# Normalised-Laplacian graph propagation feeding a gated Mamba block, eight batches

A Trainium2 kernel in raw Bass, and a series of changes to it. Each change is traced through the code, then its result is given.

A prologue symmetrises the adjacency matrix, scales it into a Laplacian and stores it as fp16 high and low halves, while the first batch's node features are loaded into `xhat` and normalised. Then `every_step` runs a software pipeline over 8 batches of 4 column groups: graph propagation (`gn`), in-projection and convolution (`ap`), the chunked state-space scan (`bk`), and output (`tl`) each work on a different group in one step. TensorE accumulates 48 `laplacian` products per group into `p_gn`. VectorE, ScalarE and GpSimd share the normalisations, the exponentials and the scan operands, and the sync engine issues the DMAs. Every engine has its own instruction stream, so order comes from counting semaphores whose expected values are computed from the group index.

## The inputs

The reference program's inputs, by name, type and shape:

~~~text
x: float32 [8, 2048, 128]
adj: float32 [2048, 2048]
L0_gnn_W: float32 [128, 128]
L0_ffn_W_in: float32 [128, 644]
L0_ffn_conv_w: float32 [384, 4]
L0_ffn_conv_b: float32 [384]
L0_ffn_dt_bias: float32 [4]
L0_ffn_A_log: float32 [4]
L0_ffn_D: float32 [4]
L0_ffn_norm_w: float32 [256]
L0_ffn_W_out: float32 [256, 128]
L0_ffn_W_lin: float32 [128, 128]
L0_ffn_b_lin: float32 [128]
~~~

## The kernel

This version passes the check below. Parts that the changes do not touch are left out, as marked.

~~~python
import concourse.bass as bass
from concourse import mybir
from contextlib import ExitStack
F32 = mybir.dt.float32
F16 = mybir.dt.float16
BF16 = mybir.dt.bfloat16
ACT = mybir.ActivationFunctionType
ALU = mybir.AluOpType
P = 128
B, N, F = 8, 2048, 128
KT = N // P
GC = 4
GT = GC * P
NQ = N // GT
G_ALL = B * NQ
H, HD, DS = 4, 64, 64
DI = H * HD
TAPS = 4
EPS = 1e-5
L_SCALE = 4096.0
X_SCALE = 1024.0
ATANH = [2.0000000078777487, 0.6666631593508168, 0.4002485372344133, 0.2796141883517147, 0.2817465726146668]
DT_OPS = 10
def over(ap, axis, n):
    a = ap.unsqueeze(axis)
    shape = list(a.shape)
    shape[axis] = n
    return a.to_broadcast(shape)
def gnn_mamba(nc, x, adj, gnn_W, W_in, conv_w, conv_b, dt_bias, A_log, D, norm_w, W_out, W_lin, b_lin, out):
    with ExitStack() as ctx:
        def sb(name, shape, dt=F32):
            return ctx.enter_context(nc.sbuf_tensor(name, shape, dt))
        def sem(name):
            return ctx.enter_context(nc.semaphore(name))
        lap = sb("lap", [P, KT * N])
        S_ = lap[:, :].rearrange("p (k n) -> p k n", k=KT)
        L_ = lap[:, :].bitcast(F16).rearrange("p (k q t n) -> p k q t n", k=KT, q=NQ, t=2)
# ... lines 38 to 47 left out
        CC = sb("CC", [P, GT])
        Lx = sb("Lx", [P, 2, H, P])
        CE = sb("CE", [P, 2, 2, P])
# ... lines 51 to 98 left out
        RING = len(ring)
        LAG = 3
# ... lines 101 to 106 left out
        bank = [ctx.enter_context(nc.psum_tensor(f"bank{i}", [P, 512], F32)) for i in range(8)]
# ... lines 108 to 132 left out
        t_mm, xnT_done = sem("t_mm"), sem("xnT_done")
        dt_mm, v_done, nab_done, e_done = sem("dt_mm"), sem("v_done"), sem("nab_done"), sem("e_done")
        chain, dA_done = sem("chain"), sem("dA_done")
        cum_mm, cum_done = sem("cum_mm"), sem("cum_done")
        split, parts_done, parts_mm, cumT_done = sem("split"), sem("parts_done"), sem("parts_mm"), sem("cumT_done")
        ip_mm, ip_free = sem("ip_mm"), sem("ip_free")
        raw_done, tap3_done, tap, conv_done, silu_done = sem("raw_done"), sem("tap3_done"), sem("tap"), sem("conv_done"), sem("silu_done")
        cc_in = sem("cc_in")
        g_mm, diff_mm, e_mm, mid_mm = sem("g_mm"), sem("diff_mm"), sem("e_mm"), sem("mid_mm")
        e_exp, drop_done, l_exp, gm_done = sem("e_exp"), sem("drop_done"), sem("l_exp"), sem("gm_done")
        dcy_done, dce_done, ce_done, xdd_done = sem("dcy_done"), sem("dce_done"), sem("ce_done"), sem("xdd_done")
        st_zero, xdt_done, m_done, yst_done = sem("st_zero"), sem("xdt_done"), sem("m_done"), sem("yst_done")
        gate_done, sq_done, sqs_done, ss_mm, ss_done = sem("gate_done"), sem("sq_done"), sem("sqs_done"), sem("ss_mm"), sem("ss_done")
        rms_done, out_mm, out_done = sem("rms_done"), sem("out_mm"), sem("out_done")
        stored = [sem("stored0"), sem("stored1")]
        def wait(eng, s, value):
            if isinstance(value, int) and value <= 0:
                return
            eng.wait_ge(s, value)
        def wait_apart(eng, s, value):
            wait(eng, s, value)
            if not isinstance(value, int):
                eng.sem_inc(unread, 1)
        def every_step(eng, step):
            for q in range(NQ):
                step(0, q, True, q >= 1, q >= 2, q >= 3)
            with eng.Fori(1, B - 1) as b:
                for q in range(NQ):
                    step(b, q, True, True, True, True)
            for q in range(NQ):
                step(B - 1, q, True, True, True, True)
            for q in range(3):
                step(B, q, False, q < 1, q < 2, True)
# ... lines 166 to 174 left out
        def dve_upper(k, q):
            return q >= 2 and k % 2 == 1
        def items_to(kind, m):
            return sum(it[0] == kind for it in bank_items[:m])
        def strip_end(j):
            return 1 + max(m for m, it in enumerate(bank_items) if it[1] == j)
# ... lines 181 to 183 left out
        def sum_index(j, i0):
            return items_to("sum", bank_items.index(("sum", j, i0, min(4, j - i0))))
        def upper_row(k, q):
            return S_[:, k, max(k, 4 * q) * P:(q + 1) * GT]
        l_items = [(k, q) for q in range(NQ) for k in range(KT)]
        def on_pool(m):
            return m % 3 != 0 if m < KT else m % 6 != 0
        def low_halves(m):
            return sum(not on_pool(i) for i in range(m)), sum(on_pool(i) for i in range(m))
        def fill(b, q, slot):
            if isinstance(b, int) and b == 0 and q == 0:
                return (KT, 2 * KT) if slot == 0 else (0, 0)
            if isinstance(b, int) and b == 0 and q == 1:
                return 2 * KT + 8 * slot, 2 * KT + 8 * slot + 8
            return 0, 0
# ... lines 199 to 206 left out
        def _(sp):
            a_rows = adj.rearrange("(k p) n -> k p n", p=P)
            for k in range(KT):
                sp.dma_start(S_[:, k, :], a_rows[k]).then_inc(adj_in[k], 16)
                if k == 3:
                    small = [
                        (w_in[:, :], W_in), (w_gnn[:, :], gnn_W), (wl, W_lin),
                        (wo, W_out.rearrange("(j c) k -> c j k", c=P)),
                        (cw[:, :, :], conv_w.rearrange("(j c) k -> c j k", c=P)),
                        (cb_[:, :], conv_b.rearrange("(j c) -> c j", c=P)),
                        (nwc[:, :], norm_w.rearrange("(j c) -> c j", c=P)),
                        (dtb[:, :], dt_bias.partition_broadcast(P)),
                        (aexp[:, :], A_log.partition_broadcast(P)),
                        (blin[:, :], b_lin.partition_broadcast(P)),
                    ]
                    for hh in range(2):
                        small.append((dcol[hh * HD:(hh + 1) * HD, :],
                                      D.rearrange("(j h) -> h j", h=2)[hh].partition_broadcast(HD)))
                    for dst, src in small:
                        sp.dma_start(dst, src, allow_slow_non_contiguous=True).then_inc(w_landed, 16)
                if k in (1, 2, 5, 6):
                    q = (1, 2, 5, 6).index(k)
                    if q >= 2:
                        sp.wait_ge(xh_in[q % 2], 16)
                    sp.dma_start(xhat[:, q * GC:(q + 1) * GC, :], x_tiles(x, 0, q)).then_inc(xh_in[q % 2], 16)
            def step(b, q, gn, ap, bk, tl):
                s = b * NQ + q
                if gn:
                    wait(sp, stored[q % 2], 16 * of_parity(b, q, 4))
                    sp.dma_start(x1[:, q, :, :], x_tiles(x, b, q)).then_inc(x_in[q % 2], 16)
                    if not isinstance(b, int) or b < B - 1:
                        sp.wait_ge(lo_done, 4 * b + 4)
                        sp.wait_ge(hi_done, 4 * b + 4)
                        sp.dma_start(xhat[:, q * GC:(q + 1) * GC, :],
                                     x_tiles(x, b + 1, q)).then_inc(xh_in[q % 2], 16)
                if tl:
                    bt, qt = b_and_q(b, q, 3)
                    sp.wait_ge(out_done, s - 2)
                    sp.dma_start(x_tiles(out, bt, qt), x1[:, qt, :, :]).then_inc(stored[qt % 2], 16)
                if ap:
                    g, pr = s - 1, (q - 1) % 2
                    wait_apart(sp, silu_done, 5 * g + 1)
                    wait(sp, ce_done, 4 * g)
                    wait(sp, g_mm, 4 * g)
                    for hh in range(2):
                        sp.dma_start(CC[hh * DS:(hh + 1) * DS, :], xs[DS:2 * DS, pr, 2, :]).then_inc(cc_in, 16)
            every_step(sp, step)
            sp.wait_ge(stored[0], 16 * G_ALL // 2)
            sp.wait_ge(stored[1], 16 * G_ALL // 2)
        @block.gpsimd
        def _(pool):
# ... lines 258 to 264 left out
            g_.memset(ones, 1.0).then_inc(zeroed, 1)
            pool.wait_ge(zeroed, 1)
            g_.affine_select(out=ident[:, :], in_=ident[:, :], compare_op=ALU.not_equal, fill=1.0, base=0,
                             pattern=[[-1, P]], channel_multiplier=1).then_inc(zeroed, 1)
            g_.affine_select(out=upper[:, :], in_=upper[:, :], compare_op=ALU.is_ge, fill=0.0, base=0,
                             pattern=[[1, P]], channel_multiplier=-1)
            for part in range(3):
                g_.affine_select(out=pick[:, :, :], in_=pick[:, :, :], compare_op=ALU.not_equal, fill=-1.0,
                                 base=-16 * part, pattern=[[-1, 16], [0, HD]], channel_multiplier=1).then_inc(zeroed, 1)
                pool.wait_ge(zeroed, 3 + part)
            g_.tensor_copy(identb[:, :], ident[:, :])
            g_.memset(xdtb[:, :, :], 0.0)
            g_.memset(state[:, :, :, :], 0.0).then_inc(consts_pool, 1)
            def rstd1(n):
                wait_apart(pool, mv1_done, n + 1)
                wait_apart(pool, xh_done, n)
                g_.tensor_scalar(rs1[:, :], mv1[:, :, 1], EPS, None, ALU.add).then_inc(rs1_var, 1)
                pool.wait_ge(rs1_var, n + 1)
                g_.tensor_tensor(rs1[:, :], rs1[:, :], half[:, 0:GC], ALU.pow).then_inc(rs1_done, 1)
            for n in range(NQ):
                rstd1(n)
            pool.wait_ge(rsum_done, 1)
            g_.tensor_scalar(msk[:, :], rsum[:, :], 0.0, None, ALU.is_gt).then_inc(cinv_done, 1)
            g_.tensor_scalar(cinv[:, :], rsum[:, :], 1e-37, None, ALU.max).then_inc(cinv_done, 1)
            pool.wait_ge(cinv_done, 2)
            g_.tensor_tensor(cinv[:, :], cinv[:, :], half[:, :], ALU.pow).then_inc(cinv_done, 1)
            pool.wait_ge(cinv_done, 3)
            g_.tensor_tensor(cinv[:, :], cinv[:, :], msk[:, :], ALU.mult).then_inc(cinv_done, 1)
            pool.wait_ge(cinv_done, 4)
            g_.tensor_scalar(negc[:, :], cinv[:, :], -L_SCALE, None, ALU.mult).then_inc(cinv_done, 1)
            def lap_lo(m0, m1):
                for m in range(m0, m1):
                    if on_pool(m):
                        k, q = l_items[m]
                        pool.wait_ge(lhi_done, m + 1)
                        g_.tensor_tensor(L_[:, k, q, 1, :], ring[m % RING], L_[:, k, q, 0, :],
                                         ALU.subtract).then_inc(llo_pool, 1)
            lap_lo(0, KT)
            def chunk_decay_and_ce(h, c):
                cb = c % 2
                pool.wait_ge(e_exp, 4 * h + c + 1)
                wait_apart(pool, yst_done, 4 * h + c - 1)
                g_.tensor_copy(dce[:, cb, :], CE[:, cb, :, P - 1]).then_inc(dce_done, 1)
                if c == 0:
                    pool.wait_ge(cc_in, 32 * h + 32)
                pool.wait_ge(dce_done, 4 * h + c + 1)
                g_.tensor_tensor(CE[:, cb, :, :], CE[:, cb, :, :],
                                 over(CC[:, c * P:(c + 1) * P], 1, 2), ALU.mult).then_inc(ce_done, 1)
            def chunk_xdd(h, c):
                cb = c % 2
                pool.wait_ge(xdt_done, 4 * h + c + 1)
                pool.wait_ge(dcy_done, 4 * h + c + 1)
                wait(pool, mid_mm, 4 * h + c - 1)
                g_.tensor_tensor(xdd[:, cb, :, :, :].rearrange("p h j d -> p j h d"),
                                 xdtp[:, cb, :, 0:HD].rearrange("p (j h) d -> p j h d", h=2),
                                 over(dcy[:, cb, :].rearrange("p (j h) -> p j h", h=2), 3, HD),
                                 ALU.mult).then_inc(xdd_done, 1)
            def split_cum(g, pr):
                pool.wait_ge(cum_done, g + 1)
                wait_apart(pool, parts_mm, g)
                cum_g = cum[:, pr, :]
                g_.tensor_copy(parts[:, 0, :], cum_g).then_inc(split, 1)
# ... lines 327 to 332 left out
            def step(b, q, gn, ap, bk, tl):
                s = b * NQ + q
                g, h, t = s - 1, s - 2, s - 3
                pa, pb = (q - 1) % 2, q % 2
                last = isinstance(b, int) and b >= B - 1
                if gn and not ap:
                    lap_lo(*fill(b, q, 0))
                    lap_lo(*fill(b, q, 1))
                if bk:
                    chunk_decay_and_ce(h, 0)
                if tl:
                    pool.wait_ge(ss_done, t + 1)
                    wait(pool, out_done, t)
                    g_.tensor_tensor(rms[:, :], ssm[:, :], half[:, 0:GC], ALU.pow).then_inc(rms_done, 1)
                if ap:
                    wait_apart(pool, mv2_done, g + 1)
                    g_.tensor_scalar(rs2[:, :], mv2[:, :, 1], EPS, None, ALU.add).then_inc(rs2_var, 1)
                    pool.wait_ge(rs2_var, g + 1)
                    g_.tensor_tensor(rs2[:, :], rs2[:, :], half[:, 0:GC], ALU.pow).then_inc(rs2_done, 1)
                if bk:
                    chunk_xdd(h, 0)
                elif ap:
                    lap_lo(*fill(b, q, 0))
                if bk:
                    chunk_decay_and_ce(h, 1)
                    chunk_xdd(h, 1)
                if ap:
                    qa = (q - 1) % 4
                    pool.wait_ge(xn_done, g + 1)
                    g_.tensor_tensor(x1[:, qa, :, :], x1[:, qa, :, :], over(blin[:, :], 1, GC),
                                     ALU.add).then_inc(xb_done, 1)
                if ap and not bk:
                    lap_lo(*fill(b, q, 1))
                    lap_lo(*fill(b, q, 2))
                if gn and not last:
                    rstd1(s + NQ)
                if bk:
                    chunk_decay_and_ce(h, 2)
                    chunk_xdd(h, 2)
                if ap and not bk:
                    lap_lo(*fill(b, q, 3))
                if ap:
                    split_cum(g, pa)
                if bk:
                    chunk_decay_and_ce(h, 3)
                    chunk_xdd(h, 3)
                    pool.wait_ge(sq_done, h + 1)
                    g_.tensor_tensor(ysq[:, 0, :], ysq[:, 0, :], ysq[:, 1, :], ALU.add).then_inc(sqs_done, 1)
            every_step(pool, step)
        @block.scalar
        def _(act):
            a_ = nc.scalar
            act.wait_ge(w_landed, 16 * 12)
            a_.activation(aexp[:, :], aexp[:, :], ACT.Exp).then_inc(aexp_done, 1)
            def split_hi(kk, count):
                act.wait_ge(xh_done, count)
                a_.activation(lnx[:, 4 * kk:4 * kk + 4, 0, :], xhat[:, 4 * kk:4 * kk + 4, :],
                              ACT.Copy, scale=X_SCALE).then_inc(hi_done, 1)
            for m, (kind, j, i0, n) in enumerate(bank_items):
                if kind == "mirror":
# ... lines 393 to 396 left out
                if m + 1 == strip_end(j):
                    if j in (6, 8, 10, 12):
                        split_hi((j - 6) // 2, (j - 6) // 2 + 1)
                    if j == KT - 1:
                        act.wait_ge(wot_mm, 1)
                        a_.activation(woT, p_front[:, 0:2 * P].rearrange("p (j c) -> p j c", j=2),
                                      ACT.Copy).then_inc(wot_done, 1)
                    act.wait_ge(sym_add, items_to("sum", m + 1))
                    act.wait_ge(sym_mm, m + 1)
# ... lines 406 to 409 left out
            def lap_hi(m0, m1):
                for m in range(m0, m1):
                    k, q = l_items[m]
                    act.wait_ge(lt_done, m + 1)
                    if k // 4 == q:
                        act.wait_ge(ld_done, k + 1)
                    a_.activation(L_[:, k, q, 0, :], ring[m % RING], ACT.Copy).then_inc(lhi_done, 1)
            lap_hi(0, KT)
            def exps(h, c, pr):
                cb = c % 2
                wait(act, mid_mm, 4 * h + c - 1)
                act.wait_ge(e_mm, 4 * h + c + 1)
                act.wait_ge(diff_mm, 4 * h + c + 1)
                act.wait_ge(cum_done, h + 1)
                for hh in range(H):
                    last = a_.activation(Lx[:, cb, hh, :], p_diff[:, hh * P:(hh + 1) * P], ACT.Relu,
                                         bias=cum[:, pr, c * H + hh:c * H + hh + 1])
                last.then_inc(drop_done, 1)
                a_.activation(CE[:, cb, :, :], p_e[:, 0:2 * P].rearrange("p (j l) -> p j l", j=2),
                              ACT.Exp, scale=-1.0).then_inc(e_exp, 1)
                act.wait_ge(drop_done, 4 * h + c + 1)
                a_.activation(Lx[:, cb, :, :], Lx[:, cb, :, :], ACT.Exp, scale=-1.0).then_inc(l_exp, 1)
            def conv_in(g, i, j, pr, first):
                n = 3 * g + i
                buf = (pr + i) % 2
                wait(act, conv_done, n - 1)
                if i == 0:
                    wait(act, ss_mm, g - 1)
                    wait(act, out_mm, g - 1)
                wait(act, ip_free, 3 * (g - 1) + i + 1)
                a_.activation(xraw[:, buf, 0:3], zero3[:, 0:3] if first else halo[:, 1 - pr, j, :], ACT.Copy)
                act.wait_ge(ip_mm, 5 * g + i + 1)
                a_.activation(xraw[:, buf, 3:3 + GT], p_ip[:, :], ACT.Copy).then_inc(raw_done, 1)
                a_.activation(halo[:, pr, j, :], p_ip[:, GT - 3:GT], ACT.Copy).then_inc(ip_free, 1)
                act.wait_ge(raw_done, n + 1)
                a_.activation(xs[:, pr, j, :], xraw[:, buf, 3:3 + GT], ACT.Identity, bias=cb_[:, j:j + 1],
                              scale=cw[:, j, 3:4]).then_inc(tap3_done, 1)
            def step(b, q, gn, ap, bk, tl):
                s = b * NQ + q
                g, h, t = s - 1, s - 2, s - 3
                pa, pb = (q - 1) % 2, q % 2
                last = isinstance(b, int) and b >= B - 1
                hi = gn and q == NQ - 1 and not last
# ... lines 453 to 461 left out
                if ap:
                    act.wait_ge(t_mm, g + 1)
                    wait(act, ip_mm, 5 * g)
                    a_.activation(xnT[:, :], p_front[:, :], ACT.Copy).then_inc(xnT_done, 1)
                if bk:
                    exps(h, 2, pb)
                elif ap:
                    lap_hi(*fill(b, q, 1))
                if ap:
                    act.wait_ge(nab_done, g + 1)
                    a_.activation(e_dt[:, :], nab[:, :], ACT.Exp).then_inc(e_done, 1)
                    conv_in(g, 0, 2, pa, (q - 1) % 4 == 0)
                if hi:
# ... lines 475 to 484 left out
                if ap:
                    act.wait_ge(cum_mm, g + 1)
                    a_.activation(cum[:, pa, :], p_front[:, 32:48], ACT.Copy).then_inc(cum_done, 1)
                    conv_in(g, 2, 1, pa, (q - 1) % 4 == 0)
                    act.wait_ge(parts_mm, g + 1)
                    a_.activation(cumT[:, pa, :], p_cumT, ACT.Copy).then_inc(cumT_done, 1)
                if hi:
                    act.wait_ge(gn_mm, 4 * s + 2)
                    split_hi(1, 4 * (b + 1) + 2)
                if ap:
                    for i, j in enumerate((2, 0, 1)):
                        act.wait_ge(conv_done, 3 * g + i + 1)
                        a_.activation(xs[:, pa, j, :], xs[:, pa, j, :], ACT.Silu).then_inc(silu_done, 1)
                    act.wait_ge(ip_mm, 5 * g + 4)
                    wait(act, gate_done, g - 1)
                    a_.activation(sz[:, pa, 0, :], p_ip[:, :], ACT.Silu).then_inc(silu_done, 1)
                if hi:
                    act.wait_ge(gn_mm, 4 * s + 3)
                    split_hi(2, 4 * (b + 1) + 3)
                if bk:
                    act.wait_ge(gate_done, h + 1)
                    wait(act, conv_done, 3 * (h + 2) if not isinstance(h, int) else 3 * min(h + 2, G_ALL))
                    a_.activation(ysq, xs[:, pb, 0:2, :], ACT.Square).then_inc(sq_done, 1)
                if ap:
                    act.wait_ge(ip_mm, 5 * g + 5)
                    a_.activation(sz[:, pa, 1, :], p_ip[:, :], ACT.Silu).then_inc(silu_done, 1)
                if gn:
                    act.wait_ge(gn_mm, 4 * s + 4)
                    wait(act, t_mm, s)
                    a_.activation(gT_xn[:, :], p_gn[:, :], ACT.Copy,
                                  scale=1.0 / (L_SCALE * X_SCALE)).then_inc(gT_done, 1)
                if gn and not ap:
                    lap_hi(*fill(b, q, 1))
# ... lines 518 to 520 left out
                    exps(g, 0, pa)
            every_step(act, step)
        @block.vector
        def _(dve):
            v_ = nc.vector
            v_.memset(dce[:, :, :], 0.0)
            def norm1(n, q, cs=range(GC)):
                dve.wait_ge(rs1_done, n + 1)
                for c in cs:
                    xt = xhat[:, q * GC + c, :]
                    last = v_.tensor_scalar(xt, xt, mv1[:, c, 0:1], rs1[:, c:c + 1], ALU.subtract, ALU.mult)
                if c == GC - 1:
                    last.then_inc(xh_done, 1)
            def stats1(n, q, nth, cs=range(GC)):
                dve.wait_ge(xh_in[q % 2], 16 * nth)
                for c in cs:
                    last = v_.bn_stats(st1[:, c, :], xhat[:, q * GC + c, :])
                if c == GC - 1:
                    last.then_inc(st1_done, 1)
            def aggr1(n):
                dve.wait_ge(st1_done, n + 1)
                wait_apart(dve, xh_done, n)
                for c in range(GC):
                    last = v_.bn_aggr(mv1[:, c, :], st1[:, c, :])
                last.then_inc(mv1_done, 1)
            def split_lo(kk, count):
                dve.wait_ge(hi_done, count)
                v_.scalar_tensor_tensor(lnx[:, 4 * kk:4 * kk + 4, 1, :], xhat[:, 4 * kk:4 * kk + 4, :], X_SCALE,
                                        lnx[:, 4 * kk:4 * kk + 4, 0, :], ALU.mult, ALU.subtract).then_inc(lo_done, 1)
            v_.memset(rsp[:, 0:KT:4, NQ:NQ + 1], 0.0).then_inc(relu_dve, 1)
            n_dve = 1
            for m, (kind, j, i0, n) in enumerate(bank_items):
# ... lines 553 to 557 left out
                if m + 1 == strip_end(j):
                    if j == 4:
                        dve.wait_ge(aexp_done, 1)
                        v_.tensor_scalar(aneg[:, :], aexp[:, :], -1.0, None, ALU.mult).then_inc(aneg_done, 1)
                    if j in (4, 6, 8, 10):
                        nb = (j - 4) // 2
                        stats1(nb, nb, nb // 2 + 1)
                        aggr1(nb)
                    if j in (5, 7, 9, 11):
                        norm1((j - 5) // 2, (j - 5) // 2)
                    if j in (8, 10, 12, 14):
                        split_lo((j - 8) // 2, (j - 8) // 2 + 1)
                    if any(dve_upper(k, q) for k, q in uppers[j]):
                        dve.wait_ge(sym_mm, m + 1)
                        dve.wait_ge(sym_add, items_to("sum", m + 1))
                    for k, q in uppers[j]:
# ... lines 574 to 582 left out
            for j in range(2):
                last = v_.tensor_scalar(wc[:, j, :], p_e[:, j * P:(j + 1) * P], nwc[:, j:j + 1], None, ALU.mult)
            last.then_inc(wc_done, 1)
            def diagonal(q):
                dve.wait_ge(cinv_done, 5)
                wait(dve, cbc_mm, q - 1)
                v_.tensor_tensor(diag[:, q % 2, :, :], over(ident[:, :], 1, GC), over(cinv[:, q * GC:(q + 1) * GC], 2, P),
                                 ALU.mult).then_inc(diag_done, 1)
            def lap_lo(m):
                if m >= 0 and not on_pool(m):
                    k, q = l_items[m]
                    dve.wait_ge(lhi_done, m + 1)
                    v_.tensor_tensor(L_[:, k, q, 1, :], ring[m % RING], L_[:, k, q, 0, :],
                                     ALU.subtract).then_inc(llo_dve, 1)
            def lap(m0, m1):
                for m in range(m0, m1):
                    k, q = l_items[m]
                    if m >= RING:
                        if on_pool(m - RING):
                            dve.wait_ge(llo_pool, low_halves(m - RING + 1)[1])
                        else:
                            dve.wait_ge(llo_dve, low_halves(m - RING + 1)[0])
                    if k == 0:
                        dve.wait_ge(cbc_mm, q + 1)
                    v_.scalar_tensor_tensor(ring[m % RING], S_[:, k, q * GT:(q + 1) * GT], negc[:, k:k + 1],
                                            p_col[q][:, :], ALU.mult, ALU.mult).then_inc(lt_done, 1)
                    if k // 4 == q:
                        dve.wait_ge(lt_done, m + 1)
                        dg = ring[m % RING][:, (k % 4) * P:(k % 4 + 1) * P]
                        v_.scalar_tensor_tensor(dg, ident[:, :], L_SCALE, dg, ALU.mult, ALU.add).then_inc(ld_done, 1)
                    if m - LAG not in drained:
                        lap_lo(m - LAG)
# ... lines 615 to 618 left out
            diagonal(2)
            lap(12, 14)
            diagonal(3)
            lap(14, KT)
            for m in drained:
                lap_lo(m)
            def keep_last(h, c):
                dve.wait_ge(l_exp, 4 * h + c + 1)
                wait(dve, xdd_done, 4 * h + c - 1)
                v_.tensor_copy(dcy[:, c % 2, :], Lx[:, c % 2, :, P - 1]).then_inc(dcy_done, 1)
            def operands(h, c, pr, first):
                cb = c % 2
                tg = p_tg[cb]
                if first and c == 0:
                    wait(dve, yst_done, 4 * h)
                    v_.memset(state[:, 0, :, :], 0.0)
                dve.wait_ge(g_mm, 4 * h + c + 1)
                wait(dve, m_done, 4 * h + c)
                v_.tensor_tensor(Gm[:, :], tg[:, 320:448], upper[:, :], ALU.mult).then_inc(gm_done, 1)
                wait(dve, mid_mm, 4 * h + c - 1)
                wait(dve, xdd_done, 4 * h + c - 1)
                v_.tensor_tensor(xdtp[:, cb, :, 0:HD], tg[:, 0:DI].rearrange("p (h d) -> p h d", h=H),
                                 over(dtv[:, pr, c * H:(c + 1) * H], 2, HD), ALU.mult).then_inc(xdt_done, 1)
                v_.tensor_copy(Bp[:, cb, DS:2 * DS], tg[:, DI:DI + DS])
            def decayed_g(h, c):
                cb = c % 2
                dve.wait_ge(dcy_done, 4 * h + c + 1)
                dve.wait_ge(gm_done, 4 * h + c + 1)
                v_.tensor_tensor(Lx[:, cb, :, :], over(Gm[:, :], 1, H), Lx[:, cb, :, :],
                                 ALU.mult).then_inc(m_done, 1)
            def pre(h, c, pr, first):
                keep_last(h, c)
                operands(h, c, pr, first)
                decayed_g(h, c)
            def post_state(h, c, js=range(2)):
                cb = c % 2
                dve.wait_ge(mid_mm, 4 * h + c + 1)
                for j in js:
                    for hh in range(2):
                        rows = slice(hh * DS, (hh + 1) * DS)
                        v_.scalar_tensor_tensor(
                            state[rows, 1 - cb, j, hh * HD:(hh + 1) * HD], state[rows, cb, j, hh * HD:(hh + 1) * HD],
                            dce[rows, cb, j:j + 1], p_y[rows, 2 * P + j * HD:2 * P + (j + 1) * HD], ALU.mult, ALU.add)
            def post_y(h, c, pr):
                for j in range(2):
                    xc = xs[:, pr, j, c * P:(c + 1) * P]
                    last = v_.scalar_tensor_tensor(xc, xc, dcol[:, j:j + 1], p_y[:, j * P:(j + 1) * P],
                                                   ALU.mult, ALU.add)
                last.then_inc(yst_done, 1)
            def link(g, n, pr):
                z, z2, poly = (ch[:, i, :] for i in range(3))
                if n == 0:
# ... lines 671 to 691 left out
                                           dtv[:, pr, :].rearrange("p (c h) -> p c h", h=H),
                                           over(aneg[:, :], 1, GC), ALU.mult)
                ins.then_inc(chain if n < DT_OPS else dA_done, 1)
            def conv_tap(g, i, j, k, pr):
                buf = (pr + i) % 2
                if k == 2:
                    dve.wait_ge(tap3_done, 3 * g + i + 1)
                else:
                    dve.wait_ge(tap, 6 * g + 2 * i + 2 - k)
                acc = xs[:, pr, j, :]
                v_.scalar_tensor_tensor(acc, xraw[:, buf, k:k + GT], cw[:, j, k:k + 1], acc,
                                        ALU.mult, ALU.add).then_inc(tap if k else conv_done, 1)
            def step(b, q, gn, ap, bk, tl):
                s = b * NQ + q
# ... lines 706 to 754 left out
                if bk:
                    pre(h, 1, pb, first)
                    post_state(h, 0)
                    post_y(h, 0, pb)
                elif ap:
                    lap(*fill(b, q, 1))
                if bk:
                    operands(h, 2, pb, first)
                if ap:
                    dve.wait_ge(dt_mm, g + 1)
                    wait(dve, dA_done, g)
                    v_.tensor_tensor(v_dt[:, :].rearrange("p (c h) -> p c h", h=H),
                                     p_front[:, 0:16].rearrange("p (c h) -> p c h", h=H),
                                     over(dtb[:, :], 1, GC), ALU.add).then_inc(v_done, 1)
                if bk:
                    keep_last(h, 2)
                if ln1:
                    stats1(s + NQ, q, nth, [0])
                if ap:
                    dve.wait_ge(v_done, g + 1)
                    v_.scalar_tensor_tensor(nab[:, :], v_dt[:, :], -1.0, v_dt[:, :], ALU.mult, ALU.min).then_inc(nab_done, 1)
                if bk:
                    decayed_g(h, 2)
                elif ap:
                    lap(*fill(b, q, 2))
                if ap:
                    link(g, 0, pa)
                if ln1:
                    stats1(s + NQ, q, nth, [1])
# ... lines 784 to 823 left out
                    conv_tap(g, 1, 0, 1, pa)
                if bk:
                    post_state(h, 2)
                    post_y(h, 2, pb)
                if ap:
                    conv_tap(g, 1, 0, 0, pa)
                if ln1:
                    norm1(s + NQ, q, [0, 1])
                if ap:
                    conv_tap(g, 2, 1, 2, pa)
                if ln1:
                    norm1(s + NQ, q, [2])
                if ap:
                    conv_tap(g, 2, 1, 1, pa)
                if ln1:
                    norm1(s + NQ, q, [3])
                if ap:
                    conv_tap(g, 2, 1, 0, pa)
                if bk:
                    post_state(h, 3)
                    post_y(h, 3, pb)
                    dve.wait_ge(silu_done, 5 * h + 5)
                    dve.wait_ge(yst_done, 4 * h + 4)
                    v_.tensor_tensor(xs[:, pb, 0:2, :], xs[:, pb, 0:2, :], sz[:, pb, :, :],
                                     ALU.mult).then_inc(gate_done, 1)
                if ln1 and q == NQ - 1:
                    for kk in range(4):
# ... lines 851 to 853 left out
        def _(pe):
            t_ = nc.tensor
            pe.wait_ge(consts_pool, 1)
            for m, (kind, j, i0, n) in enumerate(bank_items):
# ... lines 858 to 866 left out
                for i in range(n):
                    src = S_[:, j, (i0 + i) * P:(i0 + i + 1) * P] if kind == "sum" \
                        else S_[:, i0 + i, j * P:(j + 1) * P]
                    last = t_.transpose(bank[m % 8][:, i * P:(i + 1) * P], src, ident[:, :])
                last.then_inc(sym_mm, 1)
            pe.wait_ge(relu_act, relus_before(len(bank_items)))
            pe.wait_ge(sym_add, n_sums)
            pe.wait_ge(w_landed, 16 * 12)
            for j in range(2):
                last = t_.transpose(p_front[:, j * P:(j + 1) * P], wo[:, j, :], ident[:, :])
            last.then_inc(wot_mm, 1)
            pe.wait_ge(wot_done, 1)
            for j in range(2):
# ... lines 880 to 886 left out
            def laplacian(b, q, m0, m1):
                s = b * NQ + q
                for m in range(m0, m1):
                    k, term = m // 3, m % 3
                    if m == 0:
                        wait(pe, gT_done, s)
                        if isinstance(b, int) and b == 0:
                            pe.wait_ge(llo_dve, low_halves(KT * (q + 1))[0])
                            pe.wait_ge(llo_pool, low_halves(KT * (q + 1))[1])
                    if q == 0 and m % 12 == 0:
                        pe.wait_ge(lo_done, 4 * b + m // 12 + 1)
                        pe.wait_ge(hi_done, 4 * b + m // 12 + 1)
                    ins = t_.matmul(p_gn[:, :], lnx[:, k, term // 2, :], L_[:, k, q, term % 2, :],
                                    start=(m == 0), stop=(m == 3 * KT - 1))
                    if m % 12 == 11:
                        ins.then_inc(gn_mm, 1)
            def chunk_in(h, c, pr):
                cb = c % 2
                tg = p_tg[cb]
                cs = slice(c * P, (c + 1) * P)
                rows = cumT[:, pr, :]
                pe.wait_ge(cumT_done, h + 1)
                wait(pe, e_exp, 4 * h + c)
                for j in range(2):
                    ins = t_.matmul(p_e[:, j * P:(j + 1) * P], pick[:, c * H + 2 * j:c * H + 2 * j + 2, :].rearrange("r h d -> r (h d)"),
                                    rows, start=True, stop=True)
                ins.then_inc(e_mm, 1)
                wait(pe, drop_done, 4 * h + c)
                for hh in range(H):
                    ins = t_.matmul(p_diff[:, hh * P:(hh + 1) * P], over(pick[:, c * H + hh, 0], 1, P), rows,
                                    start=True, stop=True)
                ins.then_inc(diff_mm, 1)
                if c == 0:
                    pe.wait_ge(silu_done, 5 * h + 3)
                    pe.wait_ge(cc_in, 32 * h + 32)
                wait(pe, m_done, 4 * h + c - 1)
                t_.transpose(tg[:, 0:P], xs[:, pr, 0, cs], ident[:, :])
                t_.transpose(tg[:, P:2 * P], xs[:, pr, 1, cs], ident[:, :])
                t_.transpose(tg[:, DI:DI + DS], xs[0:DS, pr, 2, cs], ident[0:DS, 0:DS])
                t_.matmul(tg[:, 320:448], xs[0:DS, pr, 2, cs], CC[0:DS, cs], start=True, stop=True).then_inc(g_mm, 1)
            def chunk_out(h, c, tl):
                cb = c % 2
                pe.wait_ge(m_done, 4 * h + c + 1)
                pe.wait_ge(ce_done, 4 * h + c + 1)
                wait(pe, yst_done, 4 * h + c)
                if c == 0 and tl:
                    pe.wait_ge(ss_done, h)
                for j in range(2):
                    y = p_y[:, j * P:(j + 1) * P]
                    xp = xdtb[:, cb, :]
                    t_.matmul(y, xp[:, 4 * j * HD:4 * j * HD + P], Lx[:, cb, 2 * j, :], start=True, stop=False)
                    t_.matmul(y, xp[:, (4 * j + 1) * HD:(4 * j + 1) * HD + P], Lx[:, cb, 2 * j + 1, :],
                              start=False, stop=False)
                    t_.matmul(y, state[:, cb, j, :], CE[:, cb, j, :], start=False, stop=True)
                pe.wait_ge(xdd_done, 4 * h + c + 1)
                for hh in range(2):
                    ins = t_.matmul(p_y[:, 2 * P:3 * P], Bp[:, cb, (1 - hh) * DS:(1 - hh) * DS + P],
                                    xdd[:, cb, hh, :, :].rearrange("p j d -> p (j d)"), start=(hh == 0), stop=(hh == 1))
                ins.then_inc(mid_mm, 1)
            def project(g, i):
                col = (DI + 2 * P, DI, DI + P, 0, P)[i]
                if i in (1, 2, 3):
                    pe.wait_ge(ip_free, 3 * g + i)
                else:
                    wait(pe, silu_done, 5 * g + i)
                if i == 0:
                    wait(pe, out_done, g - 1)
                t_.matmul(p_ip[:, :], w_in[:, col:col + P], xnT[:, :], start=True, stop=True).then_inc(ip_mm, 1)
            def step(b, q, gn, ap, bk, tl):
                s = b * NQ + q
# ... lines 957 to 967 left out
                if tl:
# ... lines 969 to 973 left out
                    ins.then_inc(ss_mm, 1)
                    wait(pe, silu_done, 5 * (t + 2) if not isinstance(t, int) else 5 * min(t + 2, G_ALL))
                    for c in range(GC):
                        for j in range(2):
                            ins = t_.matmul(p_ip[:, c * P:(c + 1) * P], xs[:, pt, j, c * P:(c + 1) * P], wc[:, j, :],
                                            start=(j == 0), stop=(j == 1))
                    ins.then_inc(out_mm, 1)
                if bk:
                    chunk_in(h, 1, pb)
                    chunk_out(h, 0, tl)
                if gn:
                    laplacian(b, q, 4, 12)
                if ap:
                    pe.wait_ge(xn_done, g + 1)
                    for c in range(GC):
                        ins = t_.transpose(p_front[:, c * P:(c + 1) * P], gT_xn[:, c * P:(c + 1) * P], ident[:, :])
                    ins.then_inc(t_mm, 1)
                if bk:
                    chunk_in(h, 2, pb)
                if gn:
                    laplacian(b, q, 12, 15)
                if ap:
                    pe.wait_ge(xnT_done, g + 1)
                    for c in range(GC):
                        ins = t_.matmul(p_front[:, c * H:(c + 1) * H], xnT[:, c * P:(c + 1) * P],
                                        w_in[:, 2 * DI + 2 * DS:2 * DI + 2 * DS + H], start=True, stop=True)
                    ins.then_inc(dt_mm, 1)
                    project(g, 0)
                if gn:
                    laplacian(b, q, 15, 15)
                if bk:
                    chunk_out(h, 1, tl)
                if ap:
                    project(g, 1)
                if bk:
                    chunk_in(h, 3, pb)
                if gn:
                    laplacian(b, q, 15, 24)
                if ap:
                    pe.wait_ge(dA_done, g + 1)
                    t_.matmul(p_front[:, 32:48], upper[:, :], dA[:, :], start=True, stop=True).then_inc(cum_mm, 1)
                if bk:
                    chunk_out(h, 2, tl)
                if ap:
                    project(g, 2)
                if gn:
                    laplacian(b, q, 24, 31)
                if ap:
                    wait_apart(pe, parts_done, g + 1)
                    t_.transpose(p_cumT, parts[:, :, :].rearrange("p a b -> p (a b)"), identb[:, :]).then_inc(parts_mm, 1)
                if bk:
                    chunk_out(h, 3, tl)
                if ap:
                    project(g, 3)
                if gn:
                    laplacian(b, q, 31, 38)
                if ap:
                    project(g, 4)
                if gn:
                    laplacian(b, q, 38, 48)
                if ap and not bk:
                    pe.wait_ge(lt_done, len(l_items))
                if ap:
                    chunk_in(g, 0, pa)
            every_step(pe, step)
_INS = ["x", "adj", "L0_gnn_W", "L0_ffn_W_in", "L0_ffn_conv_w", "L0_ffn_conv_b", "L0_ffn_dt_bias", "L0_ffn_A_log",
        "L0_ffn_D", "L0_ffn_norm_w", "L0_ffn_W_out", "L0_ffn_W_lin", "L0_ffn_b_lin"]
def kernel(**inputs):
# ... lines 1042 to 1047 left out
    for name in _INS:
        a = _np.ascontiguousarray(inputs[name])
        arrays[f"in_{name}"] = a
        args.append(nc.dram_tensor(f"in_{name}", a.shape, _mybir.dt.from_np(a.dtype), kind="ExternalInput").ap())
    o = nc.dram_tensor("out", (B, N, F), F32, kind="ExternalOutput").ap()
# ... lines 1053 to 1056 left out
~~~

## The check

Each version is built for the chip and then run in the instruction-level simulator with its race detector on. The run must end, and the outputs must be finite and agree with the reference within bounds. A version can fail by a data race (a PSUM bank conflict among them), a semaphore race, a deadlock, NaN or inf, wrong values, a read of memory that it has not written, or a refusal by the build. The simulator fills memory that was never written with NaN and refuses most reads of bytes that still belong to an earlier tile.

## Change 1, to the kernel above

~~~diff
--- before.py
+++ after.py
@@ -281,8 +281,15 @@
                 g_.tensor_scalar(rs1[:, :], mv1[:, :, 1], EPS, None, ALU.add).then_inc(rs1_var, 1)
                 pool.wait_ge(rs1_var, n + 1)
                 g_.tensor_tensor(rs1[:, :], rs1[:, :], half[:, 0:GC], ALU.pow).then_inc(rs1_done, 1)
+            def norm1(n, q):
+                wait_apart(pool, rs1_done, n + 1)
+                for c in range(GC):
+                    xt = xhat[:, q * GC + c, :]
+                    last = g_.tensor_scalar(xt, xt, mv1[:, c, 0:1], rs1[:, c:c + 1], ALU.subtract, ALU.mult)
+                last.then_inc(xh_done, 1)
             for n in range(NQ):
                 rstd1(n)
+                norm1(n, n)
             pool.wait_ge(rsum_done, 1)
             g_.tensor_scalar(msk[:, :], rsum[:, :], 0.0, None, ALU.is_gt).then_inc(cinv_done, 1)
             g_.tensor_scalar(cinv[:, :], rsum[:, :], 1e-37, None, ALU.max).then_inc(cinv_done, 1)
@@ -376,6 +383,9 @@
                 if bk:
                     chunk_decay_and_ce(h, 3)
                     chunk_xdd(h, 3)
+                if gn and not last:
+                    norm1(s + NQ, q)
+                if bk:
                     pool.wait_ge(sq_done, h + 1)
                     g_.tensor_tensor(ysq[:, 0, :], ysq[:, 0, :], ysq[:, 1, :], ALU.add).then_inc(sqs_done, 1)
             every_step(pool, step)
@@ -524,13 +534,6 @@
         def _(dve):
             v_ = nc.vector
             v_.memset(dce[:, :, :], 0.0)
-            def norm1(n, q, cs=range(GC)):
-                dve.wait_ge(rs1_done, n + 1)
-                for c in cs:
-                    xt = xhat[:, q * GC + c, :]
-                    last = v_.tensor_scalar(xt, xt, mv1[:, c, 0:1], rs1[:, c:c + 1], ALU.subtract, ALU.mult)
-                if c == GC - 1:
-                    last.then_inc(xh_done, 1)
             def stats1(n, q, nth, cs=range(GC)):
                 dve.wait_ge(xh_in[q % 2], 16 * nth)
                 for c in cs:
@@ -563,8 +566,6 @@
                         nb = (j - 4) // 2
                         stats1(nb, nb, nb // 2 + 1)
                         aggr1(nb)
-                    if j in (5, 7, 9, 11):
-                        norm1((j - 5) // 2, (j - 5) // 2)
                     if j in (8, 10, 12, 14):
                         split_lo((j - 8) // 2, (j - 8) // 2 + 1)
                     if any(dve_upper(k, q) for k, q in uppers[j]):
@@ -827,18 +828,9 @@
                     post_y(h, 2, pb)
                 if ap:
                     conv_tap(g, 1, 0, 0, pa)
-                if ln1:
-                    norm1(s + NQ, q, [0, 1])
-                if ap:
-                    conv_tap(g, 2, 1, 2, pa)
-                if ln1:
-                    norm1(s + NQ, q, [2])
-                if ap:
-                    conv_tap(g, 2, 1, 1, pa)
-                if ln1:
-                    norm1(s + NQ, q, [3])
-                if ap:
-                    conv_tap(g, 2, 1, 0, pa)
+                if ap:
+                    for k in (2, 1, 0):
+                        conv_tap(g, 2, 1, k, pa)
                 if bk:
                     post_state(h, 3)
                     post_y(h, 3, pb)
@@ -982,7 +974,7 @@
                     chunk_in(h, 1, pb)
                     chunk_out(h, 0, tl)
                 if gn:
-                    laplacian(b, q, 4, 12)
+                    laplacian(b, q, 4, 11)
                 if ap:
                     pe.wait_ge(xn_done, g + 1)
                     for c in range(GC):
@@ -991,7 +983,7 @@
                 if bk:
                     chunk_in(h, 2, pb)
                 if gn:
-                    laplacian(b, q, 12, 15)
+                    laplacian(b, q, 11, 12)
                 if ap:
                     pe.wait_ge(xnT_done, g + 1)
                     for c in range(GC):
@@ -1000,7 +992,7 @@
                     ins.then_inc(dt_mm, 1)
                     project(g, 0)
                 if gn:
-                    laplacian(b, q, 15, 15)
+                    laplacian(b, q, 12, 12)
                 if bk:
                     chunk_out(h, 1, tl)
                 if ap:
@@ -1008,7 +1000,7 @@
                 if bk:
                     chunk_in(h, 3, pb)
                 if gn:
-                    laplacian(b, q, 15, 24)
+                    laplacian(b, q, 12, 26)
                 if ap:
                     pe.wait_ge(dA_done, g + 1)
                     t_.matmul(p_front[:, 32:48], upper[:, :], dA[:, :], start=True, stop=True).then_inc(cum_mm, 1)
@@ -1017,7 +1009,7 @@
                 if ap:
                     project(g, 2)
                 if gn:
-                    laplacian(b, q, 24, 31)
+                    laplacian(b, q, 26, 34)
                 if ap:
                     wait_apart(pe, parts_done, g + 1)
                     t_.transpose(p_cumT, parts[:, :, :].rearrange("p a b -> p (a b)"), identb[:, :]).then_inc(parts_mm, 1)
@@ -1026,11 +1018,11 @@
                 if ap:
                     project(g, 3)
                 if gn:
-                    laplacian(b, q, 31, 38)
+                    laplacian(b, q, 34, 40)
                 if ap:
                     project(g, 4)
                 if gn:
-                    laplacian(b, q, 38, 48)
+                    laplacian(b, q, 40, 48)
                 if ap and not bk:
                     pe.wait_ge(lt_done, len(l_items))
                 if ap:
~~~

This change moves `norm1` from the vector engine to GpSimd, in the prologue and in `step`, and redraws the `laplacian` ranges on the tensor engine. Two things are to be checked: whether every `bn_stats` write to `st1` in `stats1` is ordered after the previous `aggr1` has read it, and whether the late `norm1` in GpSimd's `step` raises `xh_done` without closing a cycle of waits with `split_hi`.

`st1` is one set of four slices: `stats1` writes it with four `bn_stats`, and `aggr1` reads it with four `bn_aggr`. VectorE runs `stats1(0)` and `aggr1(0)` at `j` = 4 and `stats1(1)` at `j` = 6. `aggr1(0)` waits for `st1_done` at 1, which covers its own `bn_stats` only. Its completion shows as `mv1_done` = 1, and of the printed lines only GpSimd's `rstd1` waits for that. VectorE used to learn of it through `norm1(0, 0)` at `j` = 5, which waited for `rs1_done`. That call is gone, and `stats1(1)` waits only for `xh_in[1]` at 16, a DMA count. The `xh_done` wait in `aggr1(1)` comes after the writes. In the printed lines nothing but queue position puts the first new `bn_stats` write after `aggr1(0)`'s read.

In `step`, `norm1(s + NQ, q)` follows `rstd1(s + NQ)` and precedes the `sq_done` wait. The printed `split_hi(1, …)` and `split_hi(2, …)` at `q` = 3 need `xh_done` at 4b+6 and 4b+7, raised in steps `q` = 1 and 2. Those steps come before, and no printed GpSimd line waits on `hi_done`, so these two calls close no cycle. The unordered `st1` write is met already in the prologue.

Verdict: it fails with a data race.

Result: the version failed with a data race.

~~~text
RaceCondition: Single-core race (core 0)
WRITE(st1) without proper synchronization with prior op READ(st1) which is DVE instruction #20, but this WRITE is only synchronized with DVE instructions through #19.
Prior Instruction I-3099 : DVE BNStatsAggregate wait:S[st1_done]>=1 out=[dt.float32@mv1_set:[[8, 128], [1, 2]]] in=[dt.float32@st1_set:[[24, 128], [1, 6]]] 
Current Instruction I-3116 : DVE BNStats wait:S[xh_in1]>=16 out=[dt.float32@st1_set:[[24, 128], [1, 6]]] in=[dt.float32@xhat_set+512:[[2048, 128], [1, 128]]] 
~~~

## Change 2, to the kernel above

~~~diff
--- before.py
+++ after.py
@@ -136,7 +136,7 @@
         cum_mm, cum_done = sem("cum_mm"), sem("cum_done")
         split, parts_done, parts_mm, cumT_done = sem("split"), sem("parts_done"), sem("parts_mm"), sem("cumT_done")
         ip_mm, ip_free = sem("ip_mm"), sem("ip_free")
-        raw_done, tap3_done, tap, conv_done, silu_done = sem("raw_done"), sem("tap3_done"), sem("tap"), sem("conv_done"), sem("silu_done")
+        tap, conv_done, silu_done = sem("tap"), sem("conv_done"), sem("silu_done")
         cc_in = sem("cc_in")
         g_mm, diff_mm, e_mm, mid_mm = sem("g_mm"), sem("diff_mm"), sem("e_mm"), sem("mid_mm")
         e_exp, drop_done, l_exp, gm_done = sem("e_exp"), sem("drop_done"), sem("l_exp"), sem("gm_done")
@@ -432,18 +432,17 @@
             def conv_in(g, i, j, pr, first):
                 n = 3 * g + i
                 buf = (pr + i) % 2
+                act.wait_ge(ip_mm, 5 * g + i + 1)
                 wait(act, conv_done, n - 1)
                 if i == 0:
                     wait(act, ss_mm, g - 1)
                     wait(act, out_mm, g - 1)
                 wait(act, ip_free, 3 * (g - 1) + i + 1)
                 a_.activation(xraw[:, buf, 0:3], zero3[:, 0:3] if first else halo[:, 1 - pr, j, :], ACT.Copy)
-                act.wait_ge(ip_mm, 5 * g + i + 1)
-                a_.activation(xraw[:, buf, 3:3 + GT], p_ip[:, :], ACT.Copy).then_inc(raw_done, 1)
-                a_.activation(halo[:, pr, j, :], p_ip[:, GT - 3:GT], ACT.Copy).then_inc(ip_free, 1)
-                act.wait_ge(raw_done, n + 1)
-                a_.activation(xs[:, pr, j, :], xraw[:, buf, 3:3 + GT], ACT.Identity, bias=cb_[:, j:j + 1],
-                              scale=cw[:, j, 3:4]).then_inc(tap3_done, 1)
+                a_.activation(xraw[:, buf, 3:3 + GT], p_ip[:, :], ACT.Copy)
+                a_.activation(halo[:, pr, j, :], p_ip[:, GT - 3:GT], ACT.Copy)
+                a_.activation(xs[:, pr, j, :], p_ip[:, :], ACT.Identity, bias=cb_[:, j:j + 1],
+                              scale=cw[:, j, 3:4]).then_inc(ip_free, 1)
             def step(b, q, gn, ap, bk, tl):
                 s = b * NQ + q
                 g, h, t = s - 1, s - 2, s - 3
@@ -622,34 +621,26 @@
             lap(14, KT)
             for m in drained:
                 lap_lo(m)
-            def keep_last(h, c):
-                dve.wait_ge(l_exp, 4 * h + c + 1)
-                wait(dve, xdd_done, 4 * h + c - 1)
-                v_.tensor_copy(dcy[:, c % 2, :], Lx[:, c % 2, :, P - 1]).then_inc(dcy_done, 1)
-            def operands(h, c, pr, first):
+            def pre(h, c, pr, first):
                 cb = c % 2
                 tg = p_tg[cb]
                 if first and c == 0:
                     wait(dve, yst_done, 4 * h)
                     v_.memset(state[:, 0, :, :], 0.0)
                 dve.wait_ge(g_mm, 4 * h + c + 1)
+                wait(dve, mid_mm, 4 * h + c - 1)
+                wait(dve, xdd_done, 4 * h + c - 1)
                 wait(dve, m_done, 4 * h + c)
                 v_.tensor_tensor(Gm[:, :], tg[:, 320:448], upper[:, :], ALU.mult).then_inc(gm_done, 1)
-                wait(dve, mid_mm, 4 * h + c - 1)
-                wait(dve, xdd_done, 4 * h + c - 1)
+                dve.wait_ge(l_exp, 4 * h + c + 1)
+                v_.tensor_copy(dcy[:, cb, :], Lx[:, cb, :, P - 1]).then_inc(dcy_done, 1)
                 v_.tensor_tensor(xdtp[:, cb, :, 0:HD], tg[:, 0:DI].rearrange("p (h d) -> p h d", h=H),
                                  over(dtv[:, pr, c * H:(c + 1) * H], 2, HD), ALU.mult).then_inc(xdt_done, 1)
                 v_.tensor_copy(Bp[:, cb, DS:2 * DS], tg[:, DI:DI + DS])
-            def decayed_g(h, c):
-                cb = c % 2
                 dve.wait_ge(dcy_done, 4 * h + c + 1)
                 dve.wait_ge(gm_done, 4 * h + c + 1)
                 v_.tensor_tensor(Lx[:, cb, :, :], over(Gm[:, :], 1, H), Lx[:, cb, :, :],
                                  ALU.mult).then_inc(m_done, 1)
-            def pre(h, c, pr, first):
-                keep_last(h, c)
-                operands(h, c, pr, first)
-                decayed_g(h, c)
             def post_state(h, c, js=range(2)):
                 cb = c % 2
                 dve.wait_ge(mid_mm, 4 * h + c + 1)
@@ -695,7 +686,7 @@
             def conv_tap(g, i, j, k, pr):
                 buf = (pr + i) % 2
                 if k == 2:
-                    dve.wait_ge(tap3_done, 3 * g + i + 1)
+                    dve.wait_ge(ip_free, 3 * g + i + 1)
                 else:
                     dve.wait_ge(tap, 6 * g + 2 * i + 2 - k)
                 acc = xs[:, pr, j, :]
@@ -758,23 +749,19 @@
                     post_y(h, 0, pb)
                 elif ap:
                     lap(*fill(b, q, 1))
-                if bk:
-                    operands(h, 2, pb, first)
                 if ap:
                     dve.wait_ge(dt_mm, g + 1)
                     wait(dve, dA_done, g)
                     v_.tensor_tensor(v_dt[:, :].rearrange("p (c h) -> p c h", h=H),
                                      p_front[:, 0:16].rearrange("p (c h) -> p c h", h=H),
                                      over(dtb[:, :], 1, GC), ALU.add).then_inc(v_done, 1)
-                if bk:
-                    keep_last(h, 2)
                 if ln1:
                     stats1(s + NQ, q, nth, [0])
                 if ap:
                     dve.wait_ge(v_done, g + 1)
                     v_.scalar_tensor_tensor(nab[:, :], v_dt[:, :], -1.0, v_dt[:, :], ALU.mult, ALU.min).then_inc(nab_done, 1)
                 if bk:
-                    decayed_g(h, 2)
+                    pre(h, 2, pb, first)
                 elif ap:
                     lap(*fill(b, q, 2))
                 if ap:
~~~

This change drops `raw_done` and `tap3_done`, has `conv_in` read `p_ip` for the `xs` tap and signal once through `ip_free`, and folds `keep_last`, `operands` and `decayed_g` into `pre`. Two things are to be checked: whether `ip_free` at `3 * g + i + 1` covers the `xraw`, `halo` and `xs` writes, and whether `pre(h, 2, pb, first)` can meet all its waits at its new position.

`conv_in` issues four ScalarE instructions: two into `xraw`, one into `halo`, and last the `xs` tap, which carries `.then_inc(ip_free, 1)`. Block (g, i) therefore brings `ip_free` to 3g+i+1. The Trainium skill's PSUM page calls ScalarE's queue strict FIFO, so that count stands behind all four writes and the block's reads of `p_ip`. It serves both `conv_tap` and `project(g, 1)` to `project(g, 3)`. The tap reads `p_ip`, so nothing needs `raw_done`. The read of `halo[:, 1 - pr, j, :]` follows `ip_free` at 3(g-1)+i+1, and `xraw` buffer n%2 follows `conv_done` at n-1.

`pre(h, 2, pb, first)` waits for `g_mm` at 4h+3; its producer `chunk_in(h, 2)` needs `m_done` only at 4h+1, and TensorE runs it before `dt_mm`. `mid_mm` and `xdd_done` at 4h+1 belong to chunk 0, and `m_done` at 4h+2 to `pre(h, 1, pb, first)`. `l_exp` at 4h+3 comes from `exps(h, 2, pb)`, which ScalarE issues before its `nab_done` wait. `dcy_done` and `gm_done` at 4h+3 are raised earlier inside `pre` itself. Each wait has a producer that needs nothing from this call's later instructions.

Verdict: it passes the check.

Result: the version passed the check.

## Change 3, to the kernel above

~~~diff
--- before.py
+++ after.py
@@ -281,8 +281,15 @@
                 g_.tensor_scalar(rs1[:, :], mv1[:, :, 1], EPS, None, ALU.add).then_inc(rs1_var, 1)
                 pool.wait_ge(rs1_var, n + 1)
                 g_.tensor_tensor(rs1[:, :], rs1[:, :], half[:, 0:GC], ALU.pow).then_inc(rs1_done, 1)
+            def norm1(n, q):
+                wait_apart(pool, rs1_done, n + 1)
+                for c in range(GC):
+                    xt = xhat[:, q * GC + c, :]
+                    last = g_.tensor_scalar(xt, xt, mv1[:, c, 0:1], rs1[:, c:c + 1], ALU.subtract, ALU.mult)
+                last.then_inc(xh_done, 1)
             for n in range(NQ):
                 rstd1(n)
+                norm1(n, n)
             pool.wait_ge(rsum_done, 1)
             g_.tensor_scalar(msk[:, :], rsum[:, :], 0.0, None, ALU.is_gt).then_inc(cinv_done, 1)
             g_.tensor_scalar(cinv[:, :], rsum[:, :], 1e-37, None, ALU.max).then_inc(cinv_done, 1)
@@ -376,6 +383,9 @@
                 if bk:
                     chunk_decay_and_ce(h, 3)
                     chunk_xdd(h, 3)
+                if gn and not last:
+                    norm1(s + NQ, q)
+                if bk:
                     pool.wait_ge(sq_done, h + 1)
                     g_.tensor_tensor(ysq[:, 0, :], ysq[:, 0, :], ysq[:, 1, :], ALU.add).then_inc(sqs_done, 1)
             every_step(pool, step)
@@ -524,14 +534,8 @@
         def _(dve):
             v_ = nc.vector
             v_.memset(dce[:, :, :], 0.0)
-            def norm1(n, q, cs=range(GC)):
-                dve.wait_ge(rs1_done, n + 1)
-                for c in cs:
-                    xt = xhat[:, q * GC + c, :]
-                    last = v_.tensor_scalar(xt, xt, mv1[:, c, 0:1], rs1[:, c:c + 1], ALU.subtract, ALU.mult)
-                if c == GC - 1:
-                    last.then_inc(xh_done, 1)
             def stats1(n, q, nth, cs=range(GC)):
+                wait(dve, mv1_done, n)
                 dve.wait_ge(xh_in[q % 2], 16 * nth)
                 for c in cs:
                     last = v_.bn_stats(st1[:, c, :], xhat[:, q * GC + c, :])
@@ -563,8 +567,6 @@
                         nb = (j - 4) // 2
                         stats1(nb, nb, nb // 2 + 1)
                         aggr1(nb)
-                    if j in (5, 7, 9, 11):
-                        norm1((j - 5) // 2, (j - 5) // 2)
                     if j in (8, 10, 12, 14):
                         split_lo((j - 8) // 2, (j - 8) // 2 + 1)
                     if any(dve_upper(k, q) for k, q in uppers[j]):
@@ -827,18 +829,9 @@
                     post_y(h, 2, pb)
                 if ap:
                     conv_tap(g, 1, 0, 0, pa)
-                if ln1:
-                    norm1(s + NQ, q, [0, 1])
-                if ap:
-                    conv_tap(g, 2, 1, 2, pa)
-                if ln1:
-                    norm1(s + NQ, q, [2])
-                if ap:
-                    conv_tap(g, 2, 1, 1, pa)
-                if ln1:
-                    norm1(s + NQ, q, [3])
-                if ap:
-                    conv_tap(g, 2, 1, 0, pa)
+                if ap:
+                    for k in (2, 1, 0):
+                        conv_tap(g, 2, 1, k, pa)
                 if bk:
                     post_state(h, 3)
                     post_y(h, 3, pb)
@@ -1008,7 +1001,7 @@
                 if bk:
                     chunk_in(h, 3, pb)
                 if gn:
-                    laplacian(b, q, 15, 24)
+                    laplacian(b, q, 12, 26)
                 if ap:
                     pe.wait_ge(dA_done, g + 1)
                     t_.matmul(p_front[:, 32:48], upper[:, :], dA[:, :], start=True, stop=True).then_inc(cum_mm, 1)
@@ -1017,7 +1010,7 @@
                 if ap:
                     project(g, 2)
                 if gn:
-                    laplacian(b, q, 24, 31)
+                    laplacian(b, q, 26, 34)
                 if ap:
                     wait_apart(pe, parts_done, g + 1)
                     t_.transpose(p_cumT, parts[:, :, :].rearrange("p a b -> p (a b)"), identb[:, :]).then_inc(parts_mm, 1)
@@ -1026,11 +1019,11 @@
                 if ap:
                     project(g, 3)
                 if gn:
-                    laplacian(b, q, 31, 38)
+                    laplacian(b, q, 34, 40)
                 if ap:
                     project(g, 4)
                 if gn:
-                    laplacian(b, q, 38, 48)
+                    laplacian(b, q, 40, 48)
                 if ap and not bk:
                     pe.wait_ge(lt_done, len(l_items))
                 if ap:
~~~

This change moves `norm1` from the vector engine to GpSimd, adds a wait on `mv1_done` to `stats1`, and edits the later `laplacian` ranges. Two things are to be checked: whether the wait in `stats1` orders each `st1` write after the `aggr1` that reads the old values, and whether the `laplacian` calls of one `step` issue each `m` into `p_gn` exactly once.

`mv1_done` rises once per `aggr1`, on the fourth `bn_aggr`. `stats1(n)` now waits for count n, meaning tiles 0 to n-1 are aggregated; for n = 0, `wait` emits nothing. VectorE's queue is strict FIFO, so the fourth `bn_aggr` stands behind the three before it. The awaited `aggr1(n-1)` is earlier in the same stream and needs nothing of tile n. The `st1` writes are ordered and the wait is reachable.

The printed `laplacian` ranges in one `step` are (4, 12), (12, 15), (15, 15), (12, 26), (26, 34), (34, 40) and (40, 48). So `m` = 12, 13 and 14 are issued twice. All three have `k` = 4, and `start` is true only at `m` = 0. The Trainium skill's PSUM page says that a matmul without the first flag adds where the bit is set, so `p_gn` counts block 4, nodes 512 to 639, twice. At `q` = 1 that block includes the `L_SCALE` diagonal, which doubles each such node's own features. `gn_mm` fires at `m` = 11, 23, 35 and 47, still four times, so no semaphore notices and the wrong sum flows into `gT_xn`.

Verdict: it gives wrong values.

Result: the version gave wrong values.

~~~text
output 0 (8, 2048, 128): relative error 1.323e-01 (under 2e-2 is asked for); farthest at (3, 514, 78): 9.146084785461426 for 4.860185146331787
~~~

## Change 4, to the kernel above

~~~diff
--- before.py
+++ after.py
@@ -281,8 +281,15 @@
                 g_.tensor_scalar(rs1[:, :], mv1[:, :, 1], EPS, None, ALU.add).then_inc(rs1_var, 1)
                 pool.wait_ge(rs1_var, n + 1)
                 g_.tensor_tensor(rs1[:, :], rs1[:, :], half[:, 0:GC], ALU.pow).then_inc(rs1_done, 1)
+            def norm1(n, q):
+                wait_apart(pool, rs1_done, n + 1)
+                for c in range(GC):
+                    xt = xhat[:, q * GC + c, :]
+                    last = g_.tensor_scalar(xt, xt, mv1[:, c, 0:1], rs1[:, c:c + 1], ALU.subtract, ALU.mult)
+                last.then_inc(xh_done, 1)
             for n in range(NQ):
                 rstd1(n)
+                norm1(n, n)
             pool.wait_ge(rsum_done, 1)
             g_.tensor_scalar(msk[:, :], rsum[:, :], 0.0, None, ALU.is_gt).then_inc(cinv_done, 1)
             g_.tensor_scalar(cinv[:, :], rsum[:, :], 1e-37, None, ALU.max).then_inc(cinv_done, 1)
@@ -376,6 +383,9 @@
                 if bk:
                     chunk_decay_and_ce(h, 3)
                     chunk_xdd(h, 3)
+                if gn and not last:
+                    norm1(s + NQ, q)
+                if bk:
                     pool.wait_ge(sq_done, h + 1)
                     g_.tensor_tensor(ysq[:, 0, :], ysq[:, 0, :], ysq[:, 1, :], ALU.add).then_inc(sqs_done, 1)
             every_step(pool, step)
@@ -827,18 +837,9 @@
                     post_y(h, 2, pb)
                 if ap:
                     conv_tap(g, 1, 0, 0, pa)
-                if ln1:
-                    norm1(s + NQ, q, [0, 1])
-                if ap:
-                    conv_tap(g, 2, 1, 2, pa)
-                if ln1:
-                    norm1(s + NQ, q, [2])
-                if ap:
-                    conv_tap(g, 2, 1, 1, pa)
-                if ln1:
-                    norm1(s + NQ, q, [3])
-                if ap:
-                    conv_tap(g, 2, 1, 0, pa)
+                if ap:
+                    for k in (2, 1, 0):
+                        conv_tap(g, 2, 1, k, pa)
                 if bk:
                     post_state(h, 3)
                     post_y(h, 3, pb)
@@ -982,7 +983,7 @@
                     chunk_in(h, 1, pb)
                     chunk_out(h, 0, tl)
                 if gn:
-                    laplacian(b, q, 4, 12)
+                    laplacian(b, q, 4, 11)
                 if ap:
                     pe.wait_ge(xn_done, g + 1)
                     for c in range(GC):
@@ -991,7 +992,7 @@
                 if bk:
                     chunk_in(h, 2, pb)
                 if gn:
-                    laplacian(b, q, 12, 15)
+                    laplacian(b, q, 11, 12)
                 if ap:
                     pe.wait_ge(xnT_done, g + 1)
                     for c in range(GC):
@@ -1000,7 +1001,7 @@
                     ins.then_inc(dt_mm, 1)
                     project(g, 0)
                 if gn:
-                    laplacian(b, q, 15, 15)
+                    laplacian(b, q, 12, 12)
                 if bk:
                     chunk_out(h, 1, tl)
                 if ap:
@@ -1008,7 +1009,7 @@
                 if bk:
                     chunk_in(h, 3, pb)
                 if gn:
-                    laplacian(b, q, 15, 24)
+                    laplacian(b, q, 12, 26)
                 if ap:
                     pe.wait_ge(dA_done, g + 1)
                     t_.matmul(p_front[:, 32:48], upper[:, :], dA[:, :], start=True, stop=True).then_inc(cum_mm, 1)
@@ -1017,7 +1018,7 @@
                 if ap:
                     project(g, 2)
                 if gn:
-                    laplacian(b, q, 24, 31)
+                    laplacian(b, q, 26, 34)
                 if ap:
                     wait_apart(pe, parts_done, g + 1)
                     t_.transpose(p_cumT, parts[:, :, :].rearrange("p a b -> p (a b)"), identb[:, :]).then_inc(parts_mm, 1)
@@ -1026,11 +1027,11 @@
                 if ap:
                     project(g, 3)
                 if gn:
-                    laplacian(b, q, 31, 38)
+                    laplacian(b, q, 34, 40)
                 if ap:
                     project(g, 4)
                 if gn:
-                    laplacian(b, q, 38, 48)
+                    laplacian(b, q, 40, 48)
                 if ap and not bk:
                     pe.wait_ge(lt_done, len(l_items))
                 if ap:
~~~

This change adds a GpSimd `norm1` in the prologue and in `step`, removes the vector engine's `norm1` calls from `step`, and redraws the `laplacian` ranges. Two things are to be checked: whether each `xhat` tile is normalised, and `xh_done` raised, exactly once per `n` in the prologue, and whether each `stats1` write to `st1` is ordered after the preceding `aggr1` has read it.

GpSimd's prologue loop now runs `rstd1(n)` and then `norm1(n, n)` for n = 0 to 3, rewriting `xhat[:, q * GC + c, :]` in place and raising `xh_done`. VectorE's own `norm1` definition remains in the file. So do its prologue calls under `if j in (5, 7, 9, 11)`, which rewrite the same four tiles and raise `xh_done` as well. For tile 0 both functions wait for `rs1_done` at 1 and for nothing else. That count is raised by the `pow` in `rstd1(0)`, before GpSimd's first `tensor_scalar` on `xhat`. VectorE's read of the tile therefore has no order against GpSimd's write of it. The tile can be normalised twice or from half-written data, and `xh_done` receives 8 increments in the prologue where 4 tiles exist.

For `st1`, the retained VectorE `norm1(n - 1)` stands before `stats1(n)` in the prologue. It waits for `rs1_done` at n, which `rstd1(n - 1)` raises only after `mv1_done` at n. The prologue writes of `st1` are thus ordered after `aggr1`. The first unordered pair is the two accesses to `xhat`, met at the first tile, before any `step`.

Verdict: it fails with a data race.

Result: the version failed with a data race.

~~~text
RaceCondition: Single-core race (core 0)
READ(xhat) without proper synchronization with prior op WRITE(xhat) which is Pool instruction #23, but this READ is only synchronized with Pool instructions through #22.
Prior Instruction I-353 :  PL TensorScalarPtr wait:S[rs1_done]>=1 out=[dt.float32@xhat_set:[[2048, 128], [1, 128]]] in=[dt.float32@xhat_set:[[2048, 128], [1, 128]], dt.float32@mv1_set:[[8, 128], [1, 1]], dt.float32@rs1_set:[[4, 128], [1, 1]]] op0=AluOpType.subtract reverse0=False op1=AluOpType.mult reverse1=False apply_transpose=False is_tensor_scalar_addr=False is_scalar_tensor_tensor=False is_tensor_tensor_scan=False negate_second_output=False 
[cut]
~~~

## Change 5, to the kernel above

~~~diff
--- before.py
+++ after.py
@@ -695,7 +695,7 @@
             def conv_tap(g, i, j, k, pr):
                 buf = (pr + i) % 2
                 if k == 2:
-                    dve.wait_ge(tap3_done, 3 * g + i + 1)
+                    dve.wait_ge(ip_free, 3 * g + i + 1)
                 else:
                     dve.wait_ge(tap, 6 * g + 2 * i + 2 - k)
                 acc = xs[:, pr, j, :]
@@ -758,8 +758,6 @@
                     post_y(h, 0, pb)
                 elif ap:
                     lap(*fill(b, q, 1))
-                if bk:
-                    operands(h, 2, pb, first)
                 if ap:
                     dve.wait_ge(dt_mm, g + 1)
                     wait(dve, dA_done, g)
~~~

This change makes the first `conv_tap` of each block wait on `ip_free` in place of `tap3_done`, and removes the call `operands(h, 2, pb, first)` from the vector engine's `step`. Two things are to be checked: whether `ip_free` at `3 * g + i + 1` implies that `conv_in` has finished writing `xs`, and whether `gm_done` and `xdt_done` reach every count waited for from chunk 2 on.

In `conv_in`, `ip_free` is raised by the copy into `halo[:, pr, j, :]`. After it come `act.wait_ge(raw_done, n + 1)` and the `Identity` activation that writes `xs[:, pr, j, :]`, and that activation raises only `tap3_done`. Take g = 0, i = 1, j = 0: the `halo` copy brings `ip_free` to 2 while the `xs` write is still to come. `conv_tap` at `k` = 2 now waits for `ip_free` at 3·0+1+1 = 2, then reads and rewrites `acc = xs[:, pr, j, :]`. The count it waits for precedes the write it needs, so the tap can accumulate onto old `xs` contents and then be overwritten. This is an unordered read of `xs` after a ScalarE write.

`gm_done` and `xdt_done` are raised only inside `operands`, once per chunk. Chunk 2 keeps `keep_last(h, 2)` and `decayed_g(h, 2)` but has lost `operands`. At h = 0, chunks 0 and 1 give `gm_done` = 2, while `decayed_g(0, 2)` waits for 3 on VectorE, the only engine that raises it, so it would stand forever. That is a second fault, but `decayed_g(0, 2)` runs in step s = 2, whereas the taps of g = 0 run in step s = 1. The race on `xs` is met first.

Verdict: it fails with a data race.

Result: the version failed with a data race.

~~~text
RaceCondition: Single-core race (core 0)
READ(xs) without proper synchronization with prior op WRITE(xs) which is Activation instruction #135, but this READ is only synchronized with Activation instructions through #134.
Prior Instruction I-1642 : ACT Activation wait:S[raw_done]>=2 out=[dt.float32@xs_set:[[3072, 128], [1, 512]]] in=[dt.float32@xraw_set+518:[[1030, 128], [1, 512]], dt.float32@cb__set:[[3, 128], [1, 1]], dt.float32@cw_set+3:[[12, 128], [1, 1]], 0] func=ActivationFunctionType.Identity  update:S[tap3_done]++1
[cut]
~~~
